# A change to a kernel

A Trainium2 kernel in raw Bass. Each change is traced through the code before it is run; then its result is given, and at the end why.

## The inputs

From the reference program:

~~~python
kernel_name = 'mk_adj_preln_d4_adj_r2_2b8be6'
~~~

The reference program's inputs, by name, type and shape:

~~~text
x: float32 [4096, 128]
adj: float32 [4096, 4096]
L0_gnn_gat_W: float32 [3, 128, 128]
L0_gnn_gat_a: float32 [3, 256, 1]
L0_gnn_edge_Wih: float32 [384, 128]
L0_gnn_edge_Whh: float32 [384, 128]
L0_gnn_edge_bih: float32 [384]
L0_gnn_edge_bhh: float32 [384]
L0_gnn_node_Wih: float32 [384, 128]
L0_gnn_node_Whh: float32 [384, 128]
L0_gnn_node_bih: float32 [384]
L0_gnn_node_bhh: float32 [384]
L1_gnn_weight: float32 [128, 128]
L1_gnn_bias: float32 [128]
L2_gnn_W: float32 [128, 128]
L2_gnn_attn_src: float32 [1, 128]
L2_gnn_attn_dst: float32 [1, 128]
L3_gnn_evals: float32 [4096]
L3_gnn_t: float32 [1]
~~~

## The kernel

This version passes the check below. Parts that the changes do not touch are left out, as marked.

~~~python
from contextlib import ExitStack, nullcontext
import concourse.bass as bass
from concourse import mybir
F32 = mybir.dt.float32
BF16 = mybir.dt.bfloat16
I32 = mybir.dt.int32
ALU = mybir.AluOpType
ACT = mybir.ActivationFunctionType
AX = mybir.AxisListType
P = 128
N = 4096
C = 128
T = N // P
CH = 512
Q = N // CH
B = CH // P
G = T // B
SLOT = B * CH
HALF = N // 2
HEADS = 3
N_LOADS = 18
FAR = 3e38
BIG = 1e30
FAR_UNIT = 2.0 ** 64
STEEP = 2.0 ** 126
NEAR_UNIT = 2.0 ** -64
TINY = 1e-15
MAXNORM = 1.0 - 1e-5
CLIP = 1.0 - 2.0 ** -23
SLOPE = 0.2
LINKS_3, LINKS_5 = 54, 13
NEG0 = 32
VC = 1 + 3 * 2 * HEADS
class Chain:
    def __init__(self, engine, sem):
        self.engine, self.sem, self.at, self.n = engine, sem, 0, 0
    def __call__(self, instruction):
        self.n += 1
        instruction.then_inc(self.sem, 1)
        self.engine.wait_ge(self.sem, self.at + self.n)
    def also(self, instruction):
        self.n += 1
        instruction.then_inc(self.sem, 1)
    def enter(self, i, per):
        self.kept, self.per = self.at + self.n, per
        self.at, self.n = i * per + self.kept, 0
    def leave(self, times):
        assert self.n == self.per, (self.n, self.per)
        self.at, self.n = self.kept + times * self.per, 0
class Count:
    def __init__(self):
        self.at, self.n = 0, 0
    def __call__(self):
        self.n += 1
        return self.at + self.n
    def enter(self, i, per):
        self.kept, self.per = self.at + self.n, per
        self.at, self.n = i * per + self.kept, 0
    def leave(self, times):
        assert self.n == self.per, (self.n, self.per)
        self.at, self.n = self.kept + times * self.per, 0
def s_flat(s, i):
    return s[:, 3 * i:3 * i + 3, :].rearrange("p a t -> p (a t)")
def build(nc, x, adj, adjT, diag, gatW, gatWT, gata, wih, whh, bih, bhh, w1, bias1, w2, att_s, att_d,
          evals, t_in, ident_in, notI_in, sel_in, out):
    PASS_EDGES, PASS_MAX, PASS_HEADS, PASS_HYP, PASS_GATMAX, PASS_GAT, PASS_SPEC, PASS_BACK = range(8)
    used = [8 * p + 8 * (p > PASS_MAX) for p in range(8)]
    ctx = ExitStack()
    with ctx:
        def sb(name, shape, dt=F32):
            return ctx.enter_context(nc.sbuf_tensor(name, shape, dt))
        def sem(name):
            return ctx.enter_context(nc.semaphore(name))
        banks = [ctx.enter_context(nc.psum_tensor(f"bank{i}", [P, CH], F32)) for i in range(8)]
        arena = sb("arena", [P, 189 * 256])
        def at(kb, *dims, dt=F32):
            n = 1
            for d in dims:
                n *= d
            words = n if dt == F32 else n // 2
            start = int(kb * 256)
            v = arena[:, start:start + words]
            if dt != F32:
                v = v.bitcast(dt)
            if len(dims) == 1:
                return v
            names = "abcd"[:len(dims)]
            return v.rearrange(f"p ({' '.join(names)}) -> p {' '.join(names)}", **dict(zip(names, dims)))
        ring = [at(8 * s, SLOT) for s in range(G)]
        ring_all = at(0, G * SLOT)
        groups = [r.rearrange("p (b i) -> p b i", b=B) for r in ring]
        X = at(64, T, C)
        R = 80
        H = at(R, T, C)
        HT = at(R + 16, N)
        mask_pos = [at(R + 32 + 4 * i, B, CH, dt=BF16) for i in range(2)]
        mask_neg = [at(R + 40 + 4 * i, B, CH, dt=BF16) for i in range(2)]
        ep, dd = at(R + 32, N)[0:4, :], at(R + 50, N)[0:HEADS, :]
        slope_p, slope_m, em = (at(R + 66 + 2 * i, CH) for i in range(3))
        sums = at(R + 72, N)
        gwT = at(R + 88, HEADS * C)
        V, VR = at(R + 90, T, 2 * HEADS), at(R + 91, T, 2 * HEADS)
        V19 = at(R + 92, T, VC, dt=BF16)
        gw = at(R + 104, HEADS * C)
        NM, DEN = at(R + 105.5, 2, T * HEADS), at(R + 106.25, 2, T * HEADS)
        sup_c = at(R + 107, CH)
        rows = at(R + 80, P)[0:HEADS * T, :]
        e_bc = at(R + 32, 2 * HEADS, HALF)
        no_edge, not_positive_edge = (at(R + 80 + 4 * i, HALF, dt=BF16) for i in range(2))
        signed_e = at(R + 88, HALF)
        logits = [at(R + 16, HALF), at(R + 24, HALF), at(R + 96, HALF)]
        hW = at(R + 32, T, HEADS * C)
        hT_pair = [at(R + 30, CH), at(R + 102, CH)]
        probs = [at(R + o, B, CH) for o in (80, 88, 96, 0)]
# ... lines 115 to 122 left out
        TMP = at(R + 48, T, C)
        ACC = at(R + 64, T, C)
        chunk = at(R + 80, CH)
        src_bc = at(R + 16, N)
# ... lines 127 to 141 left out
        U = sb("U", [P, 2 * HEADS])
# ... lines 143 to 152 left out
        flag = sb("flag", [NEG0 + 1, 1])
        flag_i = sb("flag_i", [NEG0 + 1, 1], I32)
        nmx = sb("nmx", [P, G * HEADS])
        nmf = sb("nmf", [P, 3, HEADS * T])
        s = sb("s", [P, 19, T])
        s4 = sb("s4", [P, 13, B])
        bn, mv = sb("bn", [P, B, 6]), sb("mv", [P, B, 2])
        ln = sb("ln", [P, 4, B])
        ones = sb("ones", [P, 1])
        sup_d = nc.dram_tensor("sup_d", (P, CH + N), F32, kind="Internal").ap()
        attT_d = nc.dram_tensor("attT_d", (P, CH + N), F32, kind="Internal").ap()
        hT_d = nc.dram_tensor("hT_d", (P, N), F32, kind="Internal").ap()
        e_d = nc.dram_tensor("e_d", (2 * HEADS, N), F32, kind="Internal").ap()
        nm_d = nc.dram_tensor("nm_d", (HEADS * T, P), F32, kind="Internal").ap()
        gat_d = nc.dram_tensor("gat_d", (3 * T, P), F32, kind="Internal").ap()
        names = """const_loaded hw_turned hw_turn_copied sums_copied support_group_ready first_dst_loaded first_loaded d_broadcast x_added gru_scaled ln_factors squares_ready dve_chain signed_chain plain_chain edges_scaled blocks_cleared edge_cols_copied ln_var ln_sd h_ready tiles_turned turn_copied u_ready v_ready v_copied
            v19_ready masks_ready support_copied support_stored edges_summed edges_ready edges_stored
            edge_cols_turned flag_ready e_broadcast logits_ready logits_used row_max_final den_scaled
            den_ready nm_turned nm_rows_ready nm_stored nm_used hw_ready hw_copied probs_ready probs_free
            heads_ready exponents_ready att_copied gates_done gate_r gate_z gate_n_in gate_n gru_out
            gru_turned x_updated mx_done mx_copied norms_ready norms_rooted tanh_in tanh_out log_in log_out
            tangent_ready chunk_evacuated chunk_turned chunk_stored acc_used gat_cols_turned gat_rows_ready
            gat_rows_stored src_broadcast gat_max_done dst_loaded gat_slope_ready gat_logit_ready
            gat_exp_ready gat_w_ready gat_w_free signs_ready signs_used den_out den_turned exp_in exp_out spec_ready ready_to_store
            out_stored ones_ready hT_stored att_stored diagonal_clear last_head_ready gat_summed no_edge_ready
                       den_summed sums_cleared pool_settled pe_settled act_settled dve_settled""".split()
        S = {n: sem(n) for n in names}
        loaded = [sem(f"tile_loaded{i}") for i in range(G)]
        nm_loaded = [sem(f"nm_loaded{i}") for i in range(2)]
        cells_loaded = [sem(f"cells_loaded{i}") for i in range(Q // 2)]
        x_loaded = [sem(f"x_loaded{i}") for i in range(4)]
# ... lines 184 to 188 left out
        def diagonal_blocks(slot):
            step = CH + P
            return arena[:, slot * SLOT:slot * SLOT + B * step].rearrange("p (b k) -> p b k", k=step)[:, :, 0:P]
        def settle(engine, name):
            engine.sem_inc(S[name], 1)
        block = ctx.enter_context(nc.Block())
        @block.sync
        def _(sp):
            def load(p, i, g, src):
                sp.wait_ge(freed[g], i + (used[p] + 1))
                dst = ring[g] if p == PASS_GATMAX else groups[g]
                sp.dma_start(dst, src).then_inc(loaded[g], 16)
            for k in range(4):
                sp.dma_start(X[:, G * k:G * k + G, :], x_v[:, G * k:G * k + G, :]).then_inc(x_loaded[k], 16)
            for dst, src in ((ident[:], ident_in), (gwT, gatWT), (ga[:], gata), (not_i[:], notI_in)):
                sp.dma_start(dst, src).then_inc(S["first_loaded"], 16)
            for g in range(G):
                sp.sem_inc(freed[g], 1)
# ... lines 207 to 232 left out
        def _(pool):
# ... lines 234 to 252 left out
            for half in range(2):
# ... lines 254 to 259 left out
                for part in (2 * half, 2 * half + 1):
                    with pool.Fori(0, 2) as i:
                        for g in range(G):
                            n = 16 * (used[PASS_MAX] + 4 * part + g // 4 + 1)
                            if part in (0, 3):
                                pool.wait_ge(loaded[g % 4], i * 32 + n)
                                settle(pool, "pool_settled")
                                d = ring_all[:, bass.ds(i * (G * P) + (g % 4 * SLOT + g * P), P)]
                                pool.tensor_tensor(d, d, not_i[:, 7 * P:8 * P], ALU.mult).then_inc(S["blocks_cleared"], 1)
                            pool.wait_ge(loaded[4 + g % 4], i * 32 + n)
                            settle(pool, "pool_settled")
                            d = diagonal_blocks(4 + g % 4)
                            m = not_i[:, bass.ds(i * P + (2 * part + 7 - g) * P, P)].unsqueeze(1).broadcast_to([P, B, P])
                            pool.tensor_tensor(d, d, m, ALU.mult).then_inc(S["support_group_ready"], 1)
                            if g == 4:
                                with pool.If(i) if part == 0 else nullcontext():
# ... lines 276 to 286 left out
            def load_nm(q, i):
                for h in range(HEADS):
                    pool.dma_start(nm_c[i][:, h, :], nm_v[h, bass.ds(q * CH, CH)].partition_broadcast(P))\
                        .then_inc(nm_loaded[i], 16)
            def weigh(q, g):
                k = HEADS * g + HEADS - 1
                pool.wait_ge(S["probs_ready"], q * (G * HEADS) + (k + 1))
                pool.wait_ge(S["diagonal_clear"], q * G + (g + 1))
                settle(pool, "pool_settled")
                pool.tensor_tensor(probs[k % 4], probs[k % 4], groups[g], ALU.mult).then_inc(S["last_head_ready"], 1)
# ... lines 297 to 322 left out
            pool.dma_start(attT_d[:, Q * CH:], att_c).then_inc(S["att_stored"], 16)
            pool.wait_ge(S["support_stored"], 16 * Q)
            for i in range(Q // 2):
                pool.dma_start(supT[:, pieces[i]], sup_d[:, CH + 2 * i * CH:CH + 2 * (i + 1) * CH]).then_inc(cells_loaded[i], 16)
                if i == 0:
                    pool.wait_ge(S["att_stored"], 16 * Q)
                    pool.dma_start(HT[:, pieces[3]], hT_d[:, pieces[3]]).then_inc(cells_loaded[3], 16)
                pool.dma_start(attT[:, pieces[i]], attT_d[:, CH + 2 * i * CH:CH + 2 * (i + 1) * CH]).then_inc(cells_loaded[i], 16)
            for q in range(Q):
                pool.wait_ge(S["gru_scaled"], q + 1)
                x4, scaled4 = X[:, B * q:B * q + B, :], x_add.rearrange("p (b c) -> p b c", b=B)
                pool.tensor_tensor(x4, x4, scaled4, ALU.add).then_inc(S["x_added"], 1)
            pool.wait_ge(S["gat_rows_ready"], 1)
            pool.dma_start(gat_d[0:T, :], rows[0:T, :]).then_inc(S["gat_rows_stored"], 16)
            pool.wait_ge(S["gat_rows_stored"], 16)
            pool.dma_start(src_bc, gat_d[0:T, :].rearrange("t p -> (t p)").partition_broadcast(P))\
                .then_inc(S["src_broadcast"], 16)
            pool.wait_ge(S["gat_rows_ready"], 2)
            pool.dma_start(gat_d[T:3 * T, :], rows[0:2 * T, :]).then_inc(S["gat_rows_stored"], 16)
            pool.wait_ge(S["gat_rows_stored"], 32)
            dst_v = gat_d[T:3 * T, :].rearrange("(h t) p -> h (t p)", h=2)
            for piece, signal in ((slice(0, CH), "first_dst_loaded"), (slice(CH, N), "dst_loaded")):
                for h in range(2):
                    pool.dma_start(dst_all[h][:, piece], dst_v[h, piece].partition_broadcast(P)).then_inc(S[signal], 16)
            def sum_weights(q, first):
                for g in range(1, G):
                    pool.wait_ge(S["gat_w_ready"], q * G + (g + 1))
                    if g > 1:
                        pool.wait_ge(S["gat_summed"], q * (G - 1) + (g - 1))
                    elif not first:
                        pool.wait_ge(S["den_summed"], q)
                    settle(pool, "pool_settled")
                    pool.tensor_tensor(w_sum, gat_p[0] if g == 1 else w_sum, gat_p[g % 4], ALU.add)\
                        .then_inc(S["gat_summed"], 1)
# ... lines 357 to 365 left out
        def _(pe):
            pe.wait_ge(S["first_loaded"], 64)
            pe.wait_ge(S["ones_ready"], 1)
            turned = [0]
            def turn(l):
                for k in range(G):
                    pe.wait_ge(S["h_ready"], G * l + k + 1)
                    if turned[0] >= 2:
                        pe.wait_ge(S["turn_copied"], turned[0] - 1)
                    for b in range(B):
                        last = pe.transpose(banks[turned[0] % 2][:, b * P:(b + 1) * P], H[:, B * k + b, :], ident[:])
                    last.then_inc(S["tiles_turned"], 1)
                    turned[0] += 1
                    yield k
            def project(k, w):
                pe.wait_ge(S["turn_copied"], G + k + 1)
                if k >= 2:
                    pe.wait_ge(S["mx_copied"], k - 1)
                for b in range(B):
                    t = B * k + b
                    last = pe.matmul(banks[2 + k % 2][:, b * P:(b + 1) * P], HT[:, t * P:(t + 1) * P], w,
                                     start=True, stop=True)
                last.then_inc(S["mx_done"], 1)
            def product(p, u, stationary, grows=None):
                def product_chunk(q, grows):
                    for g in range(G):
                        pe.wait_ge(loaded[g], q * 16 + 16 * (used[p] + 1))
                        if grows:
                            pe.wait_ge(grows[0], grows[1] + g + 1)
                        for b in range(B):
                            last = pe.matmul(banks[0][:], stationary[:, B * g + b, :], groups[g][:, b, :],
                                             start=(g == 0 and b == 0), stop=(g == G - 1 and b == B - 1))
                        last.then_inc(freed[g], 1)
                    turn_chunk(q, u)
# ... lines 400 to 403 left out
            def turn_chunk(q, u):
                pe.wait_ge(S["chunk_evacuated"], q + (8 * u + 1))
                for b in range(B):
                    last = pe.transpose(banks[1][:, b * P:(b + 1) * P], chunk[:, b * P:(b + 1) * P], ident[:])
                last.then_inc(S["chunk_turned"], 1)
            for h in range(HEADS):
                last = pe.matmul(banks[4][:, 2 * h:2 * h + 2], gwT[:, h * C:(h + 1) * C], ga[:, 2 * h:2 * h + 2],
                                 start=True, stop=True)
            last.then_inc(S["u_ready"], 1)
            pe.wait_ge(S["u_ready"], 2)
            def edge_values(k):
                pe.wait_ge(S["turn_copied"], k + 1)
                for t in range(B * k, B * k + B):
                    last = pe.matmul(banks[5][:, 6 * t:6 * t + 6], HT[:, t * P:(t + 1) * P], U[:], start=True, stop=True)
                last.then_inc(S["v_ready"], 1)
# ... lines 419 to 435 left out
            def add_parts(q, i):
                part = sums[:, bass.ds(q * CH, CH)]
                pe.matmul(banks[2 * i][0:4, :], sel[:, 0:4], part, start=True, stop=True)
                pe.matmul(banks[2 * i + 1][0:3, :], sel[:, 4:7], part, start=True, stop=True).then_inc(S["edges_summed"], 1)
# ... lines 440 to 465 left out
            def turn_group(k):
                if k >= 2:
                    pe.wait_ge(S["hw_turn_copied"], k - 1)
                for b in range(B):
                    last = pe.transpose(banks[3 + k % 2][:, b * P:(b + 1) * P], H[:, B * k + b, :], ident[:])
                last.then_inc(S["hw_turned"], 1)
# ... lines 472 to 512 left out
            def turn_gru(q):
                pe.wait_ge(S["gru_out"], min(2 * q + 3, 2 * Q))
                for b in range(B):
                    last = pe.transpose(banks[3][:, b * P:(b + 1) * P], so[q % 2][:, b * P:(b + 1) * P], ident[:])
                last.then_inc(S["gru_turned"], 1)
# ... lines 518 to 529 left out
            def turn_normalised(q):
                pe.wait_ge(S["h_ready"], q + (2 * G + 1))
                for b in range(B):
                    last = pe.transpose(banks[5][:, b * P:(b + 1) * P], h4[:, b, :], ident[:])
                last.then_inc(S["tiles_turned"], 1)
            def project_chunk(q):
                pe.wait_ge(S["turn_copied"], q + (2 * G + 1))
                for b in range(B):
                    last = pe.matmul(banks[6][:, b * P:(b + 1) * P], hT4[:, b * P:(b + 1) * P], w2s[:], start=True, stop=True)
                last.then_inc(S["mx_done"], 1)
# ... lines 540 to 582 left out
            def finish(q):
                turn_chunk(q, 1)
                pe.wait_ge(S["den_out"], q + 1)
                settle(pe, "pe_settled")
                for b in range(B):
                    last = pe.transpose(banks[4][:, b:b + 1], den_c[0:1, b * P:(b + 1) * P], ident[0:1, 0:1])
                last.then_inc(S["den_turned"], 1)
# ... lines 590 to 593 left out
            product(PASS_SPEC, 2, H, (S["h_ready"], 3 * G))
            pe.wait_ge(S["chunk_stored"], 3 * Q)
            product(PASS_BACK, 3, M1)
        @block.scalar
        def _(act):
            def root(l, q):
                act.wait_ge(S["ln_var"], q + (G * l + 1))
                act.activation(ln[:, 1, :], ln[:, 0, :], ACT.Sqrt).then_inc(S["ln_sd"], 1)
            def turn_copy(l, k):
                act.wait_ge(S["tiles_turned"], G * l + k + 1)
                act.activation(HT[:, k * CH:(k + 1) * CH], banks[(G * l + k) % 2][:], ACT.Copy)\
                    .then_inc(S["turn_copied"], 1)
            def evacuate(q, p, u):
                act.wait_ge(freed[G - 1], q + (used[p] + 2))
                act.activation(chunk, banks[0][:], ACT.Copy).then_inc(S["chunk_evacuated"], 1)
                act.wait_ge(S["chunk_turned"], q + (8 * u + 1))
            for q in range(Q):
                root(0, q)
                if q == 0:
                    act.wait_ge(S["u_ready"], 1)
                    act.activation(U[:], banks[4][:, 0:6], ACT.Copy).then_inc(S["u_ready"], 1)
                else:
                    turn_copy(0, q - 1)
            turn_copy(0, Q - 1)
            act.wait_ge(S["v_ready"], G)
            act.activation(V.rearrange("p t v -> p (t v)"), banks[5][:, 0:6 * T], ACT.Copy).then_inc(S["v_copied"], 1)
            act.wait_ge(S["sums_cleared"], 1)
            with act.Fori(0, Q) as q:
                act.wait_ge(freed[G - 1], q + 2)
                act.activation(sums[0:VC, bass.ds(q * CH, CH)], banks[3][0:VC, :], ACT.Copy).then_inc(S["sums_copied"], 1)
                act.activation(sums[NEG0:NEG0 + VC, bass.ds(q * CH, CH)], banks[4][NEG0:NEG0 + VC, :], ACT.Copy)\
                    .then_inc(S["sums_copied"], 1)
            roots, tanhs, logs = Count(), Count(), Count()
            def row_root(s_, a, b_):
                act.wait_ge(S["norms_ready"], roots())
                act.activation(s_[:, b_, :], s_[:, a, :], ACT.Sqrt).then_inc(S["norms_rooted"], 1)
            def row_tanh(s_, a, b_):
                act.wait_ge(S["tanh_in"], tanhs())
                act.activation(s_[:, b_, :], s_[:, a, :], ACT.Tanh).then_inc(S["tanh_out"], 1)
            def row_log(s_):
                act.wait_ge(S["log_in"], logs())
                act.activation(s_[:, 11, :], s_[:, 11, :], ACT.Ln).then_inc(S["log_out"], 1)
            row_root(s, 13, 13)
            row_tanh(s, 14, 14)
            for part in range(4):
                with act.Fori(0, 2) as i:
                    for g in range(G):
                        if g % 2 == 0:
                            slot = (g + 1) % 4
                            act.wait_ge(loaded[slot], i * 32 + 16 * (used[PASS_MAX] + 4 * part + (g + 1) // 4 + 1))
                            if part in (0, 3):
                                act.wait_ge(S["blocks_cleared"], i * G + (2 * G * (part // 3) + g + 2))
                            settle(act, "act_settled")
                            act.activation(not_positive_edge, ring[slot], ACT.Relu, bias=ones[:], scale=-STEEP)\
# ... lines 648 to 654 left out
                        if g in (1, 6):
                            with act.If(i) if part == 0 else nullcontext():
                                if g == 1:
                                    act.wait_ge(freed[G - 1], i * 2 + (used[PASS_MAX] + 4 * part + 1))
                                    act.activation(sup_c, banks[2][:], ACT.Copy).then_inc(S["support_copied"], 1)
                                else:
                                    act.wait_ge(S["support_stored"], i * 16 + 2 * part * 16)
                                    settle(act, "act_settled")
            act.wait_ge(freed[G - 1], used[PASS_HEADS] + 1)
            act.activation(sup_c, banks[2][:], ACT.Copy).then_inc(S["support_copied"], 1)
            act.wait_ge(S["row_max_final"], 1)
            act.activation(s_flat(s, 0), s_flat(s, 0), ACT.Exp).then_inc(S["den_scaled"], 1)
# ... lines 667 to 669 left out
            act.wait_ge(S["nm_turned"], 1)
            act.activation(rows[:], banks[0][0:HEADS * T, 0:P], ACT.Copy).then_inc(S["nm_rows_ready"], 1)
            act.wait_ge(S["d_broadcast"], 2 * 16 * HEADS)
            for t in range(T):
                act.wait_ge(S["hw_ready"], t + 1)
                act.activation(hW[:, t, :], banks[1 + t % 2][:, 0:HEADS * C], ACT.Copy).then_inc(S["hw_copied"], 1)
            with act.Fori(0, Q // 2) as qq:
                for i in range(2):
# ... lines 678 to 691 left out
            act.wait_ge(S["probs_free"], Q * G * HEADS + 4)
            act.activation(att_c, banks[1][:], ACT.Copy, scale=1.0 / HEADS).then_inc(S["att_copied"], 1)
            def scale_chunk(q):
                act.wait_ge(S["gru_turned"], q + 1)
                if q:
                    act.wait_ge(S["x_added"], q)
                for b in range(B):
                    last = act.activation(x_add[:, b * C:(b + 1) * C], banks[3][:, b * C:(b + 1) * C], ACT.Copy,
                                          scale=dg[:, B * q + b:B * q + b + 1])
                last.then_inc(S["gru_scaled"], 1)
            def relu_chunk(q):
                act.wait_ge(S["ln_factors"], q + 1)
                for b in range(B):
                    t = B * q + b
                    last = act.activation(H[:, t, :], X[:, t, :], ACT.Relu, bias=ln[:, 2, b:b + 1], scale=ln[:, 1, b:b + 1])
                last.then_inc(S["h_ready"], 1)
                act.wait_ge(S["h_ready"], G + q + 1)
            squared = Count()
            def row_squares(i, rows_of, q):
                n = squared()
                if n > 1:
                    act.wait_ge(S["squares_ready"], n - 1)
                for b in range(B):
                    t = B * q + b
                    last = act.activation(junk[:, b, :], rows_of[:, t, :], ACT.Square, accum_out=s[:, i, t:t + 1])
                last.then_inc(S["squares_ready"], 1)
# ... lines 718 to 742 left out
            def project_copy(k):
                act.wait_ge(S["mx_done"], k + 1)
                act.activation(M1[:, B * k:B * k + B, :].rearrange("p b c -> p (b c)"), banks[2 + k % 2][:], ACT.Copy)\
                    .then_inc(S["mx_copied"], 1)
                act.wait_ge(S["mx_copied"], k + 1)
                row_squares(5, M1, k)
# ... lines 749 to 770 left out
                act.wait_ge(S["tiles_turned"], q + (2 * G + 1))
# ... lines 772 to 795 left out
            def slopes(q, g, first):
                if g >= 4 or not first:
                    act.wait_ge(S["gat_w_free"], q * G + (g - 3))
                    act.wait_ge(S["gat_summed"], q * (G - 1) + (max(g - 4, 1) if g >= 4 else g - 3))
                    settle(act, "act_settled")
                for b in range(B):
                    act.activation(gat_p[g % 4][:, b, :], dst_all[1][:, bass.ds(q * CH, CH)], ACT.Identity, scale=1.0,
                                   bias=s[:, 8, B * g + b:B * g + b + 1]).then_inc(S["gat_slope_ready"], 1)
            def copy_chunk(q):
                act.wait_ge(S["gat_w_free"], q * G + G)
                act.activation(chunk, banks[0][:], ACT.Copy).then_inc(S["chunk_evacuated"], 1)
            def copy_denominators(q):
                act.wait_ge(S["den_summed"], q + 1)
                act.activation(den_c, banks[3][0:1, :], ACT.Copy).then_inc(S["den_out"], 1)
            def store_chunk(q):
                act.wait_ge(S["chunk_turned"], q + (8 + 1))
                act.activation(ACC[:, bass.ds(q * B, B), :].rearrange("p b c -> p (b c)"), banks[1][:], ACT.Copy)\
                    .then_inc(S["chunk_stored"], 1)
                act.wait_ge(S["den_turned"], q + 1)
                act.activation(s[:, 6, :][:, bass.ds(q * B, B)], banks[4][:, 0:B], ACT.Copy).then_inc(S["acc_used"], 1)
            def attention(q, first, more):
                for g in range(G):
                    if g < G - 1:
                        slopes(q, g + 1, first)
                    elif more:
                        if first:
                            act.wait_ge(S["dst_loaded"], 32)
                        slopes(q + 1, 0, False)
                    act.wait_ge(S["gat_logit_ready"], q * (G * B) + B * (g + 1))
                    flat = gat_p[g % 4].rearrange("p b i -> p (b i)")
                    act.activation(flat, flat, ACT.Exp).then_inc(S["gat_exp_ready"], 1)
                    if not first:
                        if g == 2:
                            copy_chunk(q - 1)
                        if g == 3:
                            copy_denominators(q - 1)
                        if g == 6:
                            store_chunk(q - 1)
# ... lines 834 to 870 left out
        def _(dve):
# ... lines 872 to 874 left out
            def wide(col):
                return col.unsqueeze(2).broadcast_to([P, T, C])
            def sc(i):
                return s[:, i, :]
            def ts(o, a, s1, s2, op0, op1=ALU.bypass):
                ch(v.tensor_scalar(o, a, s1, s2, op0, op1) if s2 is not None else v.tensor_scalar(o, a, s1, None, op0))
            def tt(o, a, b_, op):
                ch(v.tensor_tensor(o, a, b_, op))
            def x_tile(q, b):
                return X[:, bass.ds(q * B + b, 1), :].rearrange("p b c -> p (b c)")
            def variances(l, q):
                settle(dve, "dve_settled")
                for b in range(B):
                    (ch if b == B - 1 else ch.also)(v.bn_stats(bn[:, b, :], x_tile(q, b)))
                settle(dve, "dve_settled")
                for b in range(B):
                    (ch if b == B - 1 else ch.also)(v.bn_aggr(mv[:, b, :], bn[:, b, :]))
                v.tensor_scalar(ln[:, 0, :], mv[:, :, 1], 1e-5, None, ALU.add).then_inc(S["ln_var"], 1)
            def factors(l, q, last=True):
                r, nb = ln[:, 1, :], ln[:, 2, :]
                dve.wait_ge(S["ln_sd"], q + (G * l + 1))
                if last:
                    dve.wait_ge(S["h_ready"], q + G * l)
                ch(v.reciprocal(r, r))
                tt(ln[:, 3, :], r, r, ALU.mult)
# ... lines 900 to 902 left out
                if last:
                    final.then_inc(S["ln_factors"], 1)
                    dve.wait_ge(S["ln_factors"], q + (1 if l == 1 else Q + 1))
                else:
                    ch(final)
            def normalise(l, q, h_of):
                r, nb = ln[:, 1, :], ln[:, 2, :]
                factors(l, q, last=False)
                for b in range(B):
                    (ch if b == B - 1 else ch.also)(v.tensor_scalar(h_of[:, b, :], x_tile(q, b), r[:, b:b + 1], nb[:, b:b + 1],
                                                                    ALU.mult, ALU.add))
                v.tensor_scalar(h_of, h_of, 0.0, None, ALU.max).then_inc(S["h_ready"], 1)
                dve.wait_ge(S["h_ready"], q + (G * l + 1))
            for q in range(Q):
                if q % 2 == 0:
# ... lines 918 to 921 left out
            v.memset(sums, 0.0).then_inc(S["sums_cleared"], 1)
            dve.wait_ge(S["v_copied"], 1)
            for part in range(3):
                src = V if part == 0 else VR
# ... lines 926 to 931 left out
            def clear_diagonal(q, g, link):
                diag_ap = diagonal_blocks(g)
                m = not_i[:, bass.ds(q * P + (7 - g) * P, P)].unsqueeze(1).broadcast_to([P, B, P])
                link(v.tensor_tensor(diag_ap, diag_ap, m, ALU.mult))
            dve.wait_ge(S["first_loaded"], 64)
            with dve.Fori(0, Q) as q:
                ch.enter(q, G)
# ... lines 939 to 944 left out
                        dve.wait_ge(freed[g + 6], q + 1)
                    v.tensor_scalar(mask_pos[g % 2], groups[g], 0.0, None, ALU.is_gt).then_inc(S["masks_ready"], 1)
                    v.tensor_scalar(mask_neg[g % 2], groups[g], 0.0, None, ALU.is_lt)\
                        .then_inc(S["masks_ready"], 1)
            ch.leave(Q)
            dve.wait_ge(S["const_loaded"], 16 * N_LOADS)
            dve.wait_ge(freed[G - 1], Q + 1)
            def copy_cols(q):
                dve.wait_ge(S["edge_cols_turned"], q + 1)
                v.tensor_copy(ecol[:, B * q:B * q + B, 0:7],
                              banks[6 + q % 2][:, 0:8 * B].rearrange("p (b k) -> p b k", k=8)[:, :, 0:7])\
                    .then_inc(S["edge_cols_copied"], 1)
            for q in range(Q):
                cols, plus, minus = slice(q * CH, (q + 1) * CH), banks[2 * (q % 2)], banks[2 * (q % 2) + 1]
                dve.wait_ge(S["edges_summed"], q + 1)
                ts(slope_p[0:4, :], plus[0:4, :], SLOPE, None, ALU.mult)
                ts(slope_m[0:3, :], minus[0:3, :], SLOPE, None, ALU.mult)
                tt(ep[:, cols], slope_p[0:4, :], plus[0:4, :], ALU.max)
                tt(em[0:3, :], slope_m[0:3, :], minus[0:3, :], ALU.max)
                v.tensor_tensor(dd[:, cols], em[0:3, :], ep[0:3, cols], ALU.subtract).then_inc(S["edges_ready"], 1)
                if q:
                    copy_cols(q - 1)
            copy_cols(Q - 1)
            dve.wait_ge(S["edge_cols_copied"], Q)
            v.tensor_scalar(ep[0:3, :], ep[0:3, :], -NEAR_UNIT, None, ALU.mult).then_inc(S["edges_scaled"], 1)
            v.tensor_scalar(dd, dd, -NEAR_UNIT, None, ALU.mult).then_inc(S["edges_scaled"], 1)
            at_count = slice(NEG0, NEG0 + 1)
            ch(v.tensor_reduce(flag[at_count, :], sums[at_count, :], AX.X, ALU.max))
            v.tensor_copy(flag_i[at_count, :], flag[at_count, :]).then_inc(S["flag_ready"], 1)
            dve.wait_ge(S["flag_ready"], 1)
            any_negative = dve.value_load(flag_i[NEG0:NEG0 + 1, 0:1], min_val=0, max_val=N)
            roots, tanhs, logs = Count(), Count(), Count()
            def rooted(ins):
                ins.then_inc(S["norms_ready"], 1)
                dve.wait_ge(S["norms_rooted"], roots())
            def tanhed(ins):
                ins.then_inc(S["tanh_in"], 1)
                dve.wait_ge(S["tanh_out"], tanhs())
# ... lines 983 to 1000 left out
            def over(s_, o, a, b_):
                ch(v.reciprocal(s_[:, 12, :], s_[:, b_, :]))
                tt(s_[:, o, :], s_[:, a, :], s_[:, 12, :], ALU.mult)
# ... lines 1004 to 1018 left out
            def maxima_part(part, link, signed):
                half, on_diagonal = part // 2, part in (0, 3)
                if part % 2 == 0:
                    dve.wait_ge(S["e_broadcast"], 16 * HEADS * (half + 1))
                    if signed:
                        dve.wait_ge(S["d_broadcast"], 16 * HEADS * (half + 1))
                with dve.Fori(0, 2) as i:
                    link.enter(i, (G + 2 * G * HEADS if signed else G // 2) + 1)
                    for g in range(G):
                        half_rows = ring[g % 4]
                        dve.wait_ge(loaded[g % 4], i * 32 + 16 * (used[PASS_MAX] + 4 * part + g // 4 + 1))
                        if on_diagonal:
                            dve.wait_ge(S["blocks_cleared"], i * G + (2 * G * half + g + 1))
                        if g % 2:
                            dve.wait_ge(S["no_edge_ready"], i * (G // 2) + (G * part + (g + 1) // 2))
# ... lines 1034 to 1081 left out
                v.tensor_copy(hT_pair[k % 2], banks[3 + k % 2][:]).then_inc(S["hw_turn_copied"], 1)
            dve.wait_ge(S["hw_ready"], T)
            dve.wait_ge(S["probs_free"], 4)
            LAST = G * HEADS
# ... lines 1086 to 1108 left out
            def weigh(q, k):
                g, h = k // HEADS, k % HEADS
                if h < HEADS - 1:
                    dve.wait_ge(S["probs_ready"], q * LAST + (k + 1))
                    v.tensor_tensor(probs[k % 4], probs[k % 4], groups[g], ALU.mult).then_inc(S["heads_ready"], 1)
                elif g:
                    dve.wait_ge(S["heads_ready"], q * (G * (HEADS - 1)) + (HEADS - 1) * (g + 1))
                    dve.wait_ge(S["last_head_ready"], q * G + g)
                    v.sem_inc(freed[g - 1], 1)
            def free_last_group(q):
                dve.wait_ge(S["last_head_ready"], q * G + G)
                v.sem_inc(freed[G - 1], 1)
            def heads_pair(qq, link, signed, more):
                for i in range(2):
                    q = qq * 2 + i
                    for k in range(LAST):
                        weigh(q, k)
                        if k + 2 < LAST:
                            exponents(q, qq, i, k + 2, link, signed)
                        elif i == 0:
                            exponents(q + 1, qq, 1, k + 2 - LAST, link, signed)
                        elif more:
                            exponents(q + 1, qq + 1, 0, k + 2 - LAST, link, signed)
                    free_last_group(q)
            def heads_pass(link, signed):
                for k in range(2):
                    exponents(0, 0, 0, k, link, signed)
                per = 2 * G * (1 + signed * HEADS * (B + 1))
                with dve.Fori(0, Q // 2 - 1) as qq:
                    link.enter(qq, per)
                    heads_pair(qq, link, signed, True)
                link.leave(Q // 2 - 1)
                heads_pair(Q // 2 - 1, link, signed, False)
# ... lines 1142 to 1175 left out
            def squares(o, a, tmp):
                tt(tmp, a, a, ALU.mult)
                rooted(v.tensor_reduce(o, tmp, AX.X, ALU.add))
# ... lines 1179 to 1218 left out
            for g in range(G):
                tiles = slice(B * g, B * g + B)
                def factor(i):
                    return sc(i)[:, tiles].unsqueeze(2).broadcast_to([P, B, C])
                ch.also(v.tensor_tensor(M1[:, tiles, :], M1[:, tiles, :], factor(14), ALU.mult))
                tt(TMP[:, tiles, :], avec[:, 3, :].unsqueeze(1).broadcast_to([P, B, C]), factor(15), ALU.mult)
                v.tensor_tensor(M1[:, tiles, :], M1[:, tiles, :], TMP[:, tiles, :], ALU.add).then_inc(S["tangent_ready"], 1)
            dve.wait_ge(S["tangent_ready"], G)
            def c4(i):
                return s4[:, i, :]
            def wide4(col):
                return col.unsqueeze(2).broadcast_to([P, B, C])
            with dve.Fori(0, Q) as q:
                ch.enter(q, LINKS_3)
                for c, per in ((roots, 2), (tanhs, 2), (logs, 1)):
                    c.enter(q, per)
                dve.wait_ge(S["chunk_stored"], q + 1)
                squares(c4(3), acc4, tmp4)
                ts(acc4, acc4, 0.0, None, ALU.max)
# ... lines 1238 to 1251 left out
                tt(x4, x4, acc4, ALU.add)
                variances(2, q)
                normalise(2, q, h4)
                dve.wait_ge(S["mx_copied"], q + (G + 1))
                m4 = M2[:, bass.ds(q * B, B), :]
                for i in range(2):
                    tt(tmp4, m4, avec[:, 1 + i, :].unsqueeze(1).broadcast_to([P, B, C]), ALU.mult)
                    ch(v.tensor_reduce(s[:, i, :][:, bass.ds(q * B, B)], tmp4, AX.X, ALU.add))
            ch.leave(Q)
            for c in (roots, tanhs, logs):
                c.leave(Q)
            ts(sc(9), sc(0), -NEAR_UNIT, None, ALU.mult)
            v.tensor_scalar(sc(8), sc(0), SLOPE, None, ALU.mult).then_inc(S["gat_cols_turned"], 1)
            dve.wait_ge(S["src_broadcast"], 16)
            for half in range(2):
                with dve.Fori(0, 4) as i:
                    ch.enter(i, G + 1)
                    for g in range(G):
                        dve.wait_ge(S["signs_ready"], i * G + (4 * G * half + g + 1))
                        settle(dve, "dve_settled")
                        ch(v.tensor_tensor_reduce(masked_src, not_positive[g % 2], src_bc[:, half * HALF:(half + 1) * HALF],
                                                  FAR_UNIT, FAR, ALU.add, ALU.min, nmx[:, g:g + 1]))
                        v.sem_inc(S["signs_used"], 1)
                    ch(v.tensor_copy(s[:, 2 + half, :][:, bass.ds(i * G, G)], nmx[:, 0:G]))
                ch.leave(4)
            tt(sc(2), sc(2), sc(3), ALU.min)
            tt(sc(2), sc(1), sc(2), ALU.subtract)
            ts(sc(3), sc(2), SLOPE, None, ALU.mult)
            tt(sc(2), sc(2), sc(3), ALU.max)
            ts(sc(3), dg[:], 0.0, None, ALU.is_gt)
            tt(sc(3), sc(3), ecol[:, :, 3], ALU.add)
# ... lines 1283 to 1286 left out
            v.tensor_tensor(sc(5), sc(5), sc(2), ALU.subtract).then_inc(S["gat_max_done"], 1)
            dve.wait_ge(S["first_dst_loaded"], 32)
            def scores(q, g):
                buf = gat_p[g % 4]
                for b in range(B):
                    dve.wait_ge(S["gat_slope_ready"], q * (G * B) + (B * g + b + 1))
                    v.scalar_tensor_tensor(buf[:, b, :], dst_all[0][:, bass.ds(q * CH, CH)], s[:, 0, B * g + b:B * g + b + 1],
                                           buf[:, b, :], ALU.add, ALU.max).then_inc(S["gat_logit_ready"], 1)
            def weights(q, g):
                dve.wait_ge(loaded[g], q * 16 + 16 * (used[PASS_GAT] + 1))
                dve.wait_ge(S["gat_exp_ready"], q * G + (g + 1))
                settle(dve, "dve_settled")
                v.scalar_tensor_tensor(gat_p[g % 4], groups[g], 0.0, gat_p[g % 4], ALU.is_gt, ALU.min)\
                    .then_inc(S["gat_w_ready"], 1)
                if g:
                    dve.wait_ge(S["gat_w_ready"], q * G + g)
                    v.sem_inc(freed[g - 1], 1)
            def attention(q, more, first=False):
                for g in range(G):
                    if g < G - 1:
                        scores(q, g + 1)
                    elif more:
                        if first:
                            dve.wait_ge(S["dst_loaded"], 32)
                        scores(q + 1, 0)
                    weights(q, g)
                dve.wait_ge(S["gat_w_ready"], q * G + G)
                v.sem_inc(freed[G - 1], 1)
            scores(0, 0)
            attention(0, True, True)
            with dve.Fori(1, Q - 1) as q:
                attention(q, True)
            attention(Q - 1, False)
            dve.wait_ge(S["acc_used"], Q)
            dve.wait_ge(S["chunk_stored"], 2 * Q)
            ts(sc(6), sc(6), 1e-8, None, ALU.add)
            ch(v.reciprocal(sc(6), sc(6)))
            with dve.Fori(0, Q // 2) as qq:
                ch.enter(qq, 4)
                for q in (qq * 2, qq * 2 + 1):
                    tiles = bass.ds(q * B, B)
                    tt(ACC[:, tiles, :], ACC[:, tiles, :], wide4(sc(6)[:, tiles]), ALU.mult)
                    v.tensor_scalar(TMP[:, tiles, :], ACC[:, tiles, :], 0.0, None, ALU.min).then_inc(S["exp_in"], 1)
                    ch(v.scalar_tensor_tensor(X[:, tiles, :], ACC[:, tiles, :], 0.0, X[:, tiles, :], ALU.max, ALU.add))
            ch.leave(Q // 2)
            with dve.Fori(0, Q // 2) as qq:
                ch.enter(qq, 2 * LINKS_5)
                for q in (qq * 2, qq * 2 + 1):
                    tiles = bass.ds(q * B, B)
                    dve.wait_ge(S["exp_out"], q + 1)
                    ch(v.scalar_tensor_tensor(X[:, tiles, :], TMP[:, tiles, :], -1.0, X[:, tiles, :], ALU.add, ALU.add))
                    variances(3, q)
                    factors(3, q)
            ch.leave(Q // 2)
            ts(tv[:], tv[:], 1e-8, -1.0, ALU.max, ALU.mult)
            v.tensor_scalar(sc(7), ev[:], tv[:, 0:1], None, ALU.mult).then_inc(S["exp_in"], 1)
            with dve.Fori(0, Q) as q:
# ... lines 1344 to 1347 left out
def kernel(**inputs):
# ... lines 1349 to 1352 left out
    f = {k: np.asarray(v) for k, v in inputs.items()}
    def cols(a, n):
        return np.ascontiguousarray(a.reshape(n, P).T)
    def row(a):
        return np.ascontiguousarray(np.broadcast_to(a.reshape(1, C), (P, C)))
# ... lines 1358 to 1383 left out
    aps = [nc.dram_tensor(f"in_{k}", a.shape, mybir.dt.from_np(a.dtype), kind="ExternalInput").ap() for k, a in arrays.items()]
    out = nc.dram_tensor("out_x", (N, C), F32, kind="ExternalOutput").ap()
# ... lines 1386 to 1389 left out
~~~

## The check

Each version is built for the chip and then run in the instruction-level simulator with its race detector on. The run must end, and the outputs must be finite and agree with the reference within bounds. A version can fail by a data race, a semaphore race, a deadlock, NaN or inf, wrong values, a read of memory that it has not written, or a refusal by the build. The simulator fills memory that was never written with NaN and refuses most reads of bytes that still belong to an earlier tile.

## Change 1, to the kernel above

~~~diff
--- before.py
+++ after.py
@@ -96,7 +96,8 @@
         mask_pos = [at(R + 32 + 4 * i, B, CH, dt=BF16) for i in range(2)]
         mask_neg = [at(R + 40 + 4 * i, B, CH, dt=BF16) for i in range(2)]
         ep, dd = at(R + 32, N)[0:4, :], at(R + 50, N)[0:HEADS, :]
-        slope_p, slope_m, em = (at(R + 66 + 2 * i, CH) for i in range(3))
+        em = at(R + 70, CH)
+        slope_p, slope_m = [at(R + 66, CH), at(R + 98, CH)], [at(R + 68, CH), at(R + 100, CH)]
         sums = at(R + 72, N)
         gwT = at(R + 88, HEADS * C)
         V, VR = at(R + 90, T, 2 * HEADS), at(R + 91, T, 2 * HEADS)
@@ -165,7 +166,7 @@
         e_d = nc.dram_tensor("e_d", (2 * HEADS, N), F32, kind="Internal").ap()
         nm_d = nc.dram_tensor("nm_d", (HEADS * T, P), F32, kind="Internal").ap()
         gat_d = nc.dram_tensor("gat_d", (3 * T, P), F32, kind="Internal").ap()
-        names = """const_loaded hw_turned hw_turn_copied sums_copied support_group_ready first_dst_loaded first_loaded d_broadcast x_added gru_scaled ln_factors squares_ready dve_chain signed_chain plain_chain edges_scaled blocks_cleared edge_cols_copied ln_var ln_sd h_ready tiles_turned turn_copied u_ready v_ready v_copied
+        names = """const_loaded edges_sloped src_second_broadcast hw_turned hw_turn_copied sums_copied support_group_ready first_dst_loaded first_loaded d_broadcast x_added gru_scaled ln_factors squares_ready dve_chain signed_chain plain_chain edges_scaled blocks_cleared edge_cols_copied ln_var ln_sd h_ready tiles_turned turn_copied u_ready v_ready v_copied
             v19_ready masks_ready support_copied support_stored edges_summed edges_ready edges_stored
             edge_cols_turned flag_ready e_broadcast logits_ready logits_used row_max_final den_scaled
             den_ready nm_turned nm_rows_ready nm_stored nm_used hw_ready hw_copied probs_ready probs_free
@@ -335,8 +336,10 @@
             pool.wait_ge(S["gat_rows_ready"], 1)
             pool.dma_start(gat_d[0:T, :], rows[0:T, :]).then_inc(S["gat_rows_stored"], 16)
             pool.wait_ge(S["gat_rows_stored"], 16)
-            pool.dma_start(src_bc, gat_d[0:T, :].rearrange("t p -> (t p)").partition_broadcast(P))\
-                .then_inc(S["src_broadcast"], 16)
+            for half, signal in enumerate(("src_broadcast", "src_second_broadcast")):
+                pool.dma_start(src_bc[:, half * HALF:(half + 1) * HALF],
+                               gat_d[half * (T // 2):(half + 1) * (T // 2), :].rearrange("t p -> (t p)").partition_broadcast(P))\
+                    .then_inc(S[signal], 16)
             pool.wait_ge(S["gat_rows_ready"], 2)
             pool.dma_start(gat_d[T:3 * T, :], rows[0:2 * T, :]).then_inc(S["gat_rows_stored"], 16)
             pool.wait_ge(S["gat_rows_stored"], 32)
@@ -623,6 +626,14 @@
                 act.activation(sums[0:VC, bass.ds(q * CH, CH)], banks[3][0:VC, :], ACT.Copy).then_inc(S["sums_copied"], 1)
                 act.activation(sums[NEG0:NEG0 + VC, bass.ds(q * CH, CH)], banks[4][NEG0:NEG0 + VC, :], ACT.Copy)\
                     .then_inc(S["sums_copied"], 1)
+            for q in range(Q):
+                act.wait_ge(S["edges_summed"], q + 1)
+                if q >= 2:
+                    act.wait_ge(S["edges_ready"], q - 1)
+                act.activation(slope_p[q % 2][0:4, :], banks[2 * (q % 2)][0:4, :], ACT.Copy, scale=SLOPE)\
+                    .then_inc(S["edges_sloped"], 1)
+                act.activation(slope_m[q % 2][0:3, :], banks[2 * (q % 2) + 1][0:3, :], ACT.Copy, scale=SLOPE)\
+                    .then_inc(S["edges_sloped"], 1)
             roots, tanhs, logs = Count(), Count(), Count()
             def row_root(s_, a, b_):
                 act.wait_ge(S["norms_ready"], roots())
@@ -957,10 +968,11 @@
             for q in range(Q):
                 cols, plus, minus = slice(q * CH, (q + 1) * CH), banks[2 * (q % 2)], banks[2 * (q % 2) + 1]
                 dve.wait_ge(S["edges_summed"], q + 1)
-                ts(slope_p[0:4, :], plus[0:4, :], SLOPE, None, ALU.mult)
-                ts(slope_m[0:3, :], minus[0:3, :], SLOPE, None, ALU.mult)
-                tt(ep[:, cols], slope_p[0:4, :], plus[0:4, :], ALU.max)
-                tt(em[0:3, :], slope_m[0:3, :], minus[0:3, :], ALU.max)
+                dve.wait_ge(S["edges_sloped"], 2 * q + 2)
+                ch.also(v.tensor_tensor(ep[:, cols], slope_p[q % 2][0:4, :], plus[0:4, :], ALU.max))
+                if q:
+                    dve.wait_ge(S["edges_ready"], q)
+                tt(em[0:3, :], slope_m[q % 2][0:3, :], minus[0:3, :], ALU.max)
                 v.tensor_tensor(dd[:, cols], em[0:3, :], ep[0:3, cols], ALU.subtract).then_inc(S["edges_ready"], 1)
                 if q:
                     copy_cols(q - 1)
@@ -1264,6 +1276,8 @@
             v.tensor_scalar(sc(8), sc(0), SLOPE, None, ALU.mult).then_inc(S["gat_cols_turned"], 1)
             dve.wait_ge(S["src_broadcast"], 16)
             for half in range(2):
+                if half:
+                    dve.wait_ge(S["src_second_broadcast"], 16)
                 with dve.Fori(0, 4) as i:
                     ch.enter(i, G + 1)
                     for g in range(G):
@@ -1317,15 +1331,15 @@
             with dve.Fori(1, Q - 1) as q:
                 attention(q, True)
             attention(Q - 1, False)
-            dve.wait_ge(S["acc_used"], Q)
-            dve.wait_ge(S["chunk_stored"], 2 * Q)
-            ts(sc(6), sc(6), 1e-8, None, ALU.add)
-            ch(v.reciprocal(sc(6), sc(6)))
             with dve.Fori(0, Q // 2) as qq:
-                ch.enter(qq, 4)
+                ch.enter(qq, 8)
                 for q in (qq * 2, qq * 2 + 1):
                     tiles = bass.ds(q * B, B)
-                    tt(ACC[:, tiles, :], ACC[:, tiles, :], wide4(sc(6)[:, tiles]), ALU.mult)
+                    dve.wait_ge(S["chunk_stored"], q + (Q + 1))
+                    dve.wait_ge(S["acc_used"], q + 1)
+                    ts(c4(6), sc(6)[:, tiles], 1e-8, None, ALU.add)
+                    ch(v.reciprocal(c4(6), c4(6)))
+                    tt(ACC[:, tiles, :], ACC[:, tiles, :], wide4(c4(6)), ALU.mult)
                     v.tensor_scalar(TMP[:, tiles, :], ACC[:, tiles, :], 0.0, None, ALU.min).then_inc(S["exp_in"], 1)
                     ch(v.scalar_tensor_tensor(X[:, tiles, :], ACC[:, tiles, :], 0.0, X[:, tiles, :], ALU.max, ALU.add))
             ch.leave(Q // 2)
~~~

### Trace

1. Hunks in order.
 - Arena views: `em` stays at R+70. `slope_p` becomes a pair at R+66 and R+98, and `slope_m` a pair at R+68 and R+100, 2 KiB each.
 - Names: `edges_sloped` and `src_second_broadcast` are added.
 - Pool: the one broadcast into `src_bc` becomes two halves with separate semaphores.
 - Scalar: a new loop of Q trips writes `slope_p`/`slope_m` from banks 0 to 3.
 - Vector edges loop: the two slope multiplies go, a wait on `edges_sloped` comes, `ep` is written through `ch.also`, and there is a wait on `edges_ready`.
 - Vector gat maximum: a wait on the second half.
 - Vector tail: two whole-pass waits and two whole-row operations move into the loop, use `c4(6)`, and the chain size goes from 4 to 8.

2. Does the space at R+98 to R+102 belong to something live? `V19` has 32*19 bf16 = 1216 bytes, so it ends below R+94. `gw` starts at R+104 and `hT_pair[1]` at R+102. `logits[2]` and `probs[2]` both span R+96 to R+104. Logits are formed after `e_broadcast`, and probs later still. The edge values that are broadcast come from `ep`/`dd`, whose last chunk is made after the last slope read. Lines 115 to 122 and 127 to 141 are left out, so any further view there is unseen. Among the printed views there is no clash.

3. Edges loop, Scalar side. At q=0 it waits `edges_summed` 1, reads bank 0 rows 0:4 and bank 1 rows 0:3, and raises `edges_sloped` to 2. At q=1 it reads banks 2 and 3, giving 4. At q=2 it first waits `edges_ready` >= 1, meaning that Vector finished chunk 0, the earlier reader of pair 0. At q=7 it waits for 6, so chunks 0 to 5 are done and pair 1 is free. The reuse of each pair is ordered.

4. Can Scalar and Vector meet in one PSUM bank? The Trainium skill's PSUM page says that even two reads on the same bank and quadrant collide. Vector's `dve.wait_ge(S["edges_sloped"], 2 * q + 2)` comes before its read of `plus` and `minus`, so both Scalar reads of that chunk are complete. During Vector's chunk q, Scalar may be on q+1, in the other two banks. Vector's `copy_cols` reads banks 6 and 7. No collision follows.

5. Can PE overwrite banks under Scalar's read? The waits around `add_parts` are left out. Vector still raises `edges_ready` once per chunk, last, after `edges_sloped`; so any guard on that count now covers Scalar's reads as well. `edges_summed` sits on the second matmul, and the skill states that matmuls complete in program order, so both banks are written when Scalar starts.

6. Vector's own order. `ch.also(...)` for `ep` raises n without waiting, then `tt(em...)` raises n again and waits for both. The subtraction reads `em` and `ep` after that wait, so neither is stale. `em` is rewritten at q only after `edges_ready` >= q, so the previous subtraction has finished reading. At q=0 no such wait is needed. `ep[:, cols]` uses fresh columns in each trip. Each max has one PSUM and one SBUF input, and the subtraction's two SBUF inputs both start at partition 0. These are legal. `ch` makes two links per trip instead of four, but `enter` takes its base from `self.at + self.n`, so later bases adjust by themselves.

7. Could the inserted Scalar loop hang? Before it, Scalar finished the `sums` copies that `add_parts` consumes. After it comes `row_root`, which needs `norms_ready`; its counters are created on Vector after the edges loop. Trip q of Scalar needs only chunk q-2 from Vector, and Vector's chunk q needs Scalar's trip q. No cycle appears. The value is unchanged: a Copy with scale 0.2, then the max with the original.

8. The split broadcast. `gat_d[0:16]` flattens to 16*128 = 2048 = HALF elements for columns 0:2048, and rows 16:32 fill 2048:4096. Both DMAs are issued after `gat_rows_stored` 16, so the DRAM is written. Vector at half 0 reads `src_bc[:, 0:HALF]` under `src_broadcast` 16, and half 1 waits `src_second_broadcast` 16. Each semaphore has one DMA, so no wait can be met by the wrong increment. Could a reuse of `src_bc` begin with its second half still arriving? Vector passes the second wait before `gat_max_done`, so later scoring follows it.

9. The tail counts. The first Q raises of `chunk_stored` belong to the hyperbolic product (waited as `q + 1`), so GAT chunk q is Q+q+1: 9 at q=0, 16 at q=7. `acc_used` is raised after the denominator copy for chunk q, so q+1 is right. Links per q: `ts`, `reciprocal`, `tt`, `scalar_tensor_tensor` = 4, and two q's make 8. `c4(6)` is [P, B] and index 6 lies within 13. It is written before use, and its last read is chained before the next write. The spec loop that used `s4` has ended. `sc(6)` is read per tile group only after its own columns arrived.

10. The riskier matter is that the removed waits covered the entire pass: TMP (R+48 to R+64) may now be written while PE and Pool still handle chunk 7. Trips q=0 to 6 write R+48 to R+62 on conditions met before that chunk ends. What else lies there? The definitions of `dst_all`, `gat_p`, `w_sum` and `M2` are left out. If TMP overlapped a `gat_p` buffer, PE's last matmuls or Pool's `sum_weights` could still be reading it. If it overlapped `dst_all`, readers are only Vector's `scores` (in `ch`-independent order on Vector) and Scalar's `slopes`.

11. Testing the two readings of step 10. `dst_all` takes 32 KiB and is loaded by Pool; it likely lies outside the range of `src_bc` (R+16 to R+32). `ACC` and `chunk` hold R+64 to R+82. From R+82 to R+109 only 27 KiB remain, so R+32 to R+64 is the natural 32 KiB for `dst_all`, with `gat_p` and `w_sum` in R+16 to R+32 and above R+82. That is inference, not a printed line. Under it, Vector has waited for every `gat_slope_ready`, and its `scores` end before `weights`, through `gat_logit_ready`, Scalar's `Exp` and `gat_exp_ready`. Both readers are finished before TMP is written.

12. Other tail accesses: ACC columns of chunk q are written by Vector only after Scalar's store of q, while Scalar stores other columns. `X` is not among the printed operands of the GAT pass. Scalar's remaining chunk 7 work needs nothing further from Vector, so the new waits at q=7 are met.

13. Weighing. No printed line yields a fault. The riskiest new access is the early write of `TMP`; the completed `gat_slope_ready` and `gat_exp_ready` waits close it if it shares bytes with `dst_all` only, which the space suggests. The edge slopes are closed by `edges_sloped` and `edges_ready`. The forecast is a pass, with a data race through the unseen layout as the main alternative.

Verdict before the run: it passes the check (chance of passing: 80 in 100).

### Result

The version passed the check.

## Why change 1 passed

A near version failed with a data race:

~~~text
RaceCondition: Single-core race (core 0)
WRITE(arena) without proper synchronization with prior op READ(arena) which is DVE instruction #354, but this WRITE is only synchronized with DVE instructions through #353.
Prior Instruction I-6586 : DVE TensorTensor wait:S[dve_chain]>=207 out=[dt.float32@arena_set+33280:[[48384, 3], [1, 512]]] in=[dt.float32@arena_set+38400:[[48384, 3], [1, 512]], dt.float32@arena_set+28672:[[48384, 3], [1, 512]]] op=AluOpType.subtract  update:S[edges_ready]++1
[cut]
~~~

From that version to this one:

~~~diff
--- before.py
+++ after.py
@@ -971,4 +971,6 @@
                 dve.wait_ge(S["edges_sloped"], 2 * q + 2)
                 ch.also(v.tensor_tensor(ep[:, cols], slope_p[q % 2][0:4, :], plus[0:4, :], ALU.max))
+                if q:
+                    dve.wait_ge(S["edges_ready"], q)
                 tt(em[0:3, :], slope_m[q % 2][0:3, :], minus[0:3, :], ALU.max)
                 v.tensor_tensor(dd[:, cols], em[0:3, :], ep[0:3, cols], ALU.subtract).then_inc(S["edges_ready"], 1)
~~~

The weakest place is the reuse of the single `em` buffer. Chunk q's subtraction reads it, and chunk q+1's `tt(em[0:3, :], ...)` overwrites it. That subtraction raises `edges_ready`, not `dve_chain`. In the kernel before the change, the two `ts` slope multiplies came before the `em` write. Each `ch` waited on an instruction issued after the subtraction, so the subtraction was covered.

The change moves those multiplies to Scalar and issues the `ep` max through `ch.also`, which does not wait. The wait on `edges_sloped` does not replace them: Scalar's trip q waits on Vector only through `edges_ready` >= q - 1, and not at all for q < 2.

`dve.wait_ge(S["edges_ready"], q)` restores the order. The near version differs only by lacking it. Its message names the subtraction as the earlier reader (DVE #354), with inputs at word 38400, which is 150 KiB or R+70, so `em`, and 28672, which is R+32, the first chunk of `ep`. The write is synchronized only through #353, likely chunk 0's `em` max. The message does not name the writer; chunk 1's `em` max is likely.

The rule, from the message: on Vector, a later write needs a wait or an explicit drain covering an earlier compute instruction's read of the same bytes. What the chip does without it: not run.

The trace in hindsight. Step 6 decided it: "`em` is rewritten at q only after `edges_ready` >= q". It did not say that the removed multiplies had given this order before.

Step 9 is false in "The spec loop that used `s4` has ended". The printed earlier user of `c4` waits `chunk_stored` at `q + 1`, the hyperbolic loop before the attention pass; PE's `PASS_SPEC` product comes after it. The conclusion about `c4(6)` stands.

Step 11 guessed where `dst_all` and `gat_p` lie, as those lines are left out; step 5 rested on unseen PE waits. The pass settles in the simulator that neither gives a race. Step 13 ranked `TMP` riskiest, while the near version broke at `em`.

To carry over. When an edit takes chained instructions out of a loop or swaps a waiting link for `ch.also`, check each single buffer rewritten in the next trip: the removed waits may have been what ordered its last read.
